# A change to a kernel

A Trainium2 kernel in raw Bass. Each change is traced through the code before it is run; then its result is given, and at the end why.

## The inputs

From the reference program:

~~~python
kernel_name = 'mk_vit_tower_d2_tok_img1024_r4_b76f5e'
~~~

The reference program's inputs, by name, type and shape:

~~~text
x: float32 [64, 3, 96, 96]
L0_tok_W_lin: float32 [256, 768]
L0_tok_b_lin: float32 [256]
L0_tok_class_token: float32 [1, 1, 256]
L0_tok_position_embeddings: float32 [1, 37, 256]
L0_attn_W_up: float32 [256, 256]
L0_attn_b_up: float32 [256]
L0_attn_conv_w: float32 [128, 3]
L0_attn_conv_b: float32 [128]
L0_attn_W_delta: float32 [128, 128]
L0_attn_b_delta: float32 [128]
L0_attn_W_B: float32 [128, 64]
L0_attn_b_B: float32 [64]
L0_attn_W_C: float32 [128, 64]
L0_attn_b_C: float32 [64]
L0_attn_A_log: float32 [128, 64]
L0_attn_D_skip: float32 [128]
L0_attn_W_down: float32 [128, 256]
L0_attn_b_down: float32 [256]
L0_ffn_gate_weight: float32 [8, 256]
L0_ffn_gate_bias: float32 [8]
L0_ffn_up_weights: float32 [8, 128, 256]
L0_ffn_down_weights: float32 [8, 256, 128]
L0_ffn_shared_up_weight: float32 [512, 256]
L0_ffn_shared_down_weight: float32 [256, 512]
L1_attn_W_dq: float32 [256, 64]
L1_attn_W_uq: float32 [64, 256]
L1_attn_W_dkv: float32 [256, 64]
L1_attn_W_uk: float32 [64, 256]
L1_attn_W_uv: float32 [64, 256]
L1_attn_W_o: float32 [256, 256]
L1_ffn_Wr: float32 [256, 8]
L1_ffn_br: float32 [8]
L1_ffn_W1: float32 [8, 256, 512]
L1_ffn_b1: float32 [8, 512]
L1_ffn_W2: float32 [8, 512, 256]
L1_ffn_b2: float32 [8, 256]
~~~

## The kernel

This version passes the check below. Parts that the changes do not touch are left out, as marked.

~~~python
from contextlib import ExitStack
import concourse.bass as bass
from concourse import mybir
P = 128
NI, L = 64, 37
NP = L - 1
T = NI * L
IC = 8
CH = IC * L
NCH = NI // IC
D, HALVES = 256, 2
FK = 6
N = 64
NQ = 4
QI = NI // NQ
QT = QI * L
PAIRS = NI // 2
# ... lines 18 to 20 left out
BLK = 4
NBLK = (L - 1) // BLK
SLOTS = 2 * BLK
# ... lines 24 to 26 left out
THALF = (L + 1) // 2
# ... lines 28 to 36 left out
HEADS, DK = 16, 16
# ... lines 38 to 43 left out
ST = T // P + E8
assert ST % 4 == 2 and ST * P >= (T + E8 * (P - 1)) // P * P
ROW = 2 * D + 2
NR = 5
NOBODY = 1 << 30
F32, BF16, I32 = mybir.dt.float32, mybir.dt.bfloat16, mybir.dt.int32
# ... lines 50 to 52 left out
ds = bass.ds
# ... lines 54 to 58 left out
         ("before", P), ("not_first", E8 * TT), ("tile_ends", TT), ("one8", E8), ("slot_tile", ST),
# ... lines 60 to 75 left out
def bc(ap, axis, n):
    ap = ap.unsqueeze(axis)
    shape = list(ap.shape)
    shape[axis] = n
    return ap.broadcast_to(shape)
def build(nc, small, dense, patches, w_lin, a_rows, up0, dn0, w1, w2, b1, b2, gates_dram, slots,
          rows_dram, delta_dram, h_dram, gate_dram, out):
    with ExitStack() as ctx:
        def sb(name, shape, dt=F32):
            return ctx.enter_context(nc.sbuf_tensor(name, shape, dt))
        def sem(name):
            return ctx.enter_context(nc.semaphore(name))
        RING = SLOTS * STEP
        REST = 16608
        mem = sb("mem", [P, RING + REST])
        AREA = 30720
        def at(off, words, dt=F32):
            v = mem[:, off:off + words]
            return v if dt == F32 else v.bitcast(dt)
        def home(off, words, dt=F32):
            assert off + words <= REST
# ... lines 97 to 103 stand in the diff
        gbc = gflat.rearrange("p (a e t) -> p a e t", a=2, e=E8)
        sq = home(14336, 2 * HALVES * CH).rearrange("p (j k t) -> p j k t", j=2, k=HALVES)
        rstd = home(15520, 2 * CH).rearrange("p (j t) -> p j t", j=2)
# ... lines 107 to 121 left out
        def carve(words, dt=F32):
            v = area[:, a_off[0]:a_off[0] + words]
# ... lines 124 to 149 stand in the diff
        delta_in = [home(4096 + n * 1024, 1024, BF16).rearrange("p (g t) -> p g t", g=P // 8) for n in range(2)]
        dx_in = [home(6144 + n * 1280, 1024, BF16).rearrange("p (m x n) -> p m x n", m=GROUPS, x=4)
# ... lines 152 to 162 stand in the diff
        sright1 = at(18752, T)
# ... lines 164 to 212 left out
        ps = ctx.enter_context(nc.psum_tensor("ps", [P, 8, 512], F32))
        def S(name):
            o, w = AT[name]
            return sm[:, o:o + w]
        def W(name):
            o, w = WAT[name]
            return wd[:, o:o + w]
# ... lines 220 to 233 left out
        LN = {n: sem(f"ln_{n}") for n in ("mean", "centered", "squared", "var", "logvar", "rstd", "normed")}
        LN_FROM = {"scan": 0, "moe0": NCH, "attn": 2 * NCH, "moe1": 3 * NCH}
        up_ps, up_left, up_right = sem("up_ps"), sem("up_left"), sem("up_right")
# ... lines 237 to 243 stand in the diff
        h_out, gate_out, kept_back = sem("h_out"), sem("gate_out"), sem("kept_back")
        zeros_set = sem("zeros_set")
        delta_out, factors_out = sem("delta_out"), sem("factors_out")
# ... lines 247 to 249 left out
        injected, multed, added = sem("injected"), sem("multed"), sem("added")
# ... lines 251 to 265 left out
        empty_set, empty_out, bias_in = sem("empty_set"), sem("empty_out"), sem("bias_in")
# ... lines 267 to 334 left out
        def act_rstd(act, s, c, j, bank):
            act.wait_ge(LN["var"], LN_FROM[s] + c + 1)
            act.wait_ge(LN["normed"], LN_FROM[s] + c + 1)
            nc.scalar.activation(rstd[:, j, :], ps[:, bank, 0:CH], ACT.Ln,
                                 bias=S("eps")).then_inc(LN["logvar"], 1)
            act.wait_ge(LN["logvar"], LN_FROM[s] + c + 3)
            nc.scalar.activation(rstd[:, j, :], rstd[:, j, :], ACT.Exp,
                                 scale=-0.5).then_inc(LN["rstd"], 1)
# ... lines 343 to 348 left out
        def dve_scale(dve, s, c, j):
            dve.wait_ge(LN["rstd"], LN_FROM[s] + c + 1)
            dve.wait_ge(LN["centered"], LN_FROM[s] + c + 3)
            nc.vector.tensor_tensor(xn[:, :, ds(c * CH, CH)], xn[:, :, ds(c * CH, CH)],
                                    bc(rstd[:, j, :], 1, HALVES),
                                    ALU.mult).then_inc(LN["normed"], 1)
        def staged(eng, step, lag):
            first = lag + lag % 2
            for k in range(first):
                step(k, k % 2, lambda d: k >= d)
            with eng.Fori(first // 2, NCH // 2) as i:
                for j in range(2):
# ... lines 361 to 366 stand in the diff
            cols = logit_cols(c)
            n = CH + (TP - T if isinstance(c, int) and c == NCH - 1 else 0)
            pe.wait_ge(LN["normed"], LN_FROM[ln] + c + 3)
# ... lines 370 to 448 left out
            def step(c, cj, on):
                if not on(0):
                    return
                n = pieces(c, nt)
                for j in range(n + 2):
                    if on(1) and j == 5:
                        norm_mean(c - 1)
                    if on(1) and j == 8:
                        pe_var(pe, ln, c - 1, 1 - cj, 0)
                    if j < n:
                        g, b = piece(c, j, nt)
                        pe.wait_ge(s["relu"], g + 1)
                        pe_up(up_w, j * P, ds(c * CH, CH), 5 + b).then_inc(s["up"], 1)
                    if j == 0:
                        pe.wait_ge(s["h"], c + 1)
                    if j >= 2:
                        g, b = piece(c, j - 2, nt)
                        pe.wait_ge(s["hid"], g + 4)
                        for m in range(HALVES):
                            mm = nc.tensor.matmul(ps[:, 1 + 2 * cj + m, 0:CH],
                                                  dn_w[:, j - 2, m * P:(m + 1) * P], hid2[:, b, :],
                                                  start=(j == 2 and n == nt), stop=(j == n + 1),
                                                  skip_group_check=True)
                mm.then_inc(s["down"], 1)
# ... lines 473 to 479 left out
            def step(c, cj, on):
                if not on(0):
                    return
                n = pieces(c, nt)
                for j in range(n):
                    g, b = piece(c, j, nt)
                    act.wait_ge(s["up"], g + 1)
                    act.wait_ge(s["hid"], g + 1)
                    nc.scalar.activation(hid[:, b, :], ps[:, 5 + b, 0:CH],
                                         ACT.Relu).then_inc(s["relu"], 1)
                    if on(1) and j == 6:
                        act_square(act, ln, c - 1, 1 - cj)
                if on(1):
                    act_rstd(act, ln, c - 1, 1 - cj, 0)
# ... lines 494 to 497 left out
            def step(c, cj, on):
                if not on(0):
                    dve_center(dve, ln, c - 1, 0)
                    dve_scale(dve, ln, c - 1, 1 - cj)
                    return
                gates_in = s["gates_in0" if cj == 0 else "gates_in1"]
                start = isinstance(c, int) and c == 0
                if start:
                    dve.wait_ge(s["gates_first"], 16)
                else:
                    dve.wait_ge(gates_in, (c - cj) * 8 + 16)
                for j in range(pieces(c, nt)):
                    if start and j == EF:
                        dve.wait_ge(gates_in, 16)
                    g, b = piece(c, j, nt)
                    dve.wait_ge(s["relu"], g + 4)
                    a = hid[:, b, :]
                    if j < E8:
                        nc.vector.tensor_tensor(hid3[:, b, :], a, gbc[:, cj, j, :],
                                                ALU.mult).then_inc(s["gate1"], 1)
                        dve.wait_ge(s["gate1"], c * E8 + j + 1)
                        factor = hid3[:, b, :]
                    else:
                        factor = a
                    nc.vector.tensor_tensor(hid2[:, b, :], a, factor, ALU.mult).then_inc(s["hid"], 1)
                    if on(1) and j == 5:
                        dve_center(dve, ln, c - 1, 0)
                if on(1):
                    dve_scale(dve, ln, c - 1, 1 - cj)
                dve.wait_ge(s["down"], c + 1)
                cs = ds(c * CH, CH)
                nc.vector.tensor_tensor(hF[:, :, cs], hF[:, :, cs], ps[:, 1 + 2 * cj:3 + 2 * cj, 0:CH],
                                        ALU.add).then_inc(s["h"], 1)
# ... lines 531 to 557 left out
        def paired(buf, c0, n):
            i, q = c0 // PAIRS, c0 % PAIRS
            return buf.rearrange("p (q i l) -> p i q l", i=2, l=L)[:, i, q:q + n, :]
        def images(buf, c0, n):
            return buf.rearrange("p (i l) -> p i l", l=L)[:, c0:c0 + n, :]
# ... lines 563 to 581 left out
        def ring_bank(at_):
# ... lines 583 to 588 stand in the diff
        def _(sp):
            for h in range(2):
                ks = slice(h * FK // 2, (h + 1) * FK // 2)
                sp.dma_start(wl[:, ks, :], w_lin[:, ks, :]).then_inc(lin_in[h], 16)
                sp.dma_start(xin[:, 0, ks, :], patches[0, :, ks, :]).then_inc(
# ... lines 594 to 602 left out
            sp.dma_start(a_abs, a_rows).then_inc(a_in, 16)
# ... lines 604 to 611 stand in the diff
            sp.dma_start(gate_dram[:, 0, :], sright).then_inc(gate_out, 16)
            sp.wait_ge(x_ready, NCH)
            sp.dma_start(gate_dram[:, 1, :], xs).then_inc(gate_out, 16)
            def store_rows(which, r, parts, piece_of):
                _, _, t0, t1 = RANGES[r]
# ... lines 617 to 624 left out
            def store_dx(r):
                store_rows(0, r, dx_part, lambda rows, k0, k1: rows[:, 0:k1 - k0, :])
            def store_delta(r):
                l0, l1, _, _ = RANGES[r]
                for i in range(2):
                    for k0, k1 in TOP_TERMS:
                        sp.dma_start(delta_dram[:, k0:k1, i, l0 * PAIRS:l1 * PAIRS],
                                     delta_part[:, 0:k1 - k0, i, l0:l1, :].rearrange("p k l q -> p k (l q)")
                                     ).then_inc(delta_out, 16)
# ... lines 634 to 640 left out
            def load_inject(t):
# ... lines 642 to 647 left out
                for x in range(8):
# ... lines 649 to 673 stand in the diff
                load_inject(t)
# ... lines 675 to 688 left out
            sp.wait_ge(read_ps, 2 * L)
# ... lines 690 to 699 stand in the diff
            sp.dma_start(b1r, b1.partition_broadcast(P)).then_inc(bias_in, 16)
# ... lines 701 to 713 left out
            for u in range(-2, 0):
                load_rows(ST // 4, u)
        @block.gpsimd
# ... lines 717 to 724 stand in the diff
            nc.gpsimd.tensor_copy(a_part[0], a_abs).then_inc(a_step, 1)
            pool.wait_ge(a_step, 1)
            nc.gpsimd.tensor_tensor(a_abs, a_abs, a_part[0], ALU.subtract).then_inc(a_step, 1)
            pool.wait_ge(a_step, 2)
            nc.gpsimd.tensor_copy(a_part[1], a_abs).then_inc(a_step, 1)
            pool.wait_ge(a_step, 3)
            nc.gpsimd.tensor_tensor(a_abs, a_abs, a_part[1], ALU.subtract).then_inc(a_step, 1)
# ... lines 732 to 742 left out
            for e in range(4):
                for i in range(2):
                    nc.gpsimd.tensor_scalar(a_stat[:, :, e, i * N:(i + 1) * N],
                                            a_term.rearrange("p (g n) -> p g n", g=P // 8),
                                            S("own_row")[:, 2 * e + i:2 * e + i + 1], None,
                                            ALU.mult).then_inc(a_ready, 1)
            pool.wait_ge(up_ps, NCH)
# ... lines 750 to 760 stand in the diff
                                        ALU.subtract).then_inc(b_split, 1)
                pool.wait_ge(b_split, 4 * r + 2)
                nc.gpsimd.tensor_copy(b_part[:, 1, ts, :], b_rest[:, ts, :]).then_inc(b_split, 1)
# ... lines 764 to 770 stand in the diff
                    pool.wait_ge(read_ps, 2 * (t - SLOTS + 1))
                for i in range(2):
                    for r in range(2):
                        w0 = (y_block(t)[1] * 2 + r) * 8
                        nc.gpsimd.tensor_scalar(
                            c_win4[:, t % SLOTS * 2 + r, :, w0:w0 + 8].rearrange(
                                "p j (x i) -> p j x i", i=2)[:, :, :, i],
                            c_all[:, r * 16:r * 16 + 16, t].rearrange("p (j x) -> p j x", j=4),
                            S("c_half")[:, i:i + 1], None, ALU.mult).then_inc(window, 1)
# ... lines 780 to 785 stand in the diff
                for cj in range(2):
                    c = i * 2 + cj
                    pool.wait_ge(k_copied, c + 1)
                    for p in range(4):
                        pool.wait_ge(scores_ps, c * 4 + p + 1)
                        for a in range(2):
                            for im in range(2):
                                t0 = (2 * p + im) * L
# ... lines 794 to 817 left out
        def _(pe):
            ln = "scan"
            def pe_embed(k, j, on):
                def products(m, start=False):
                    for f in range(FK):
# ... lines 823 to 828 left out
                        mm = nc.tensor.matmul(ps[:, 2 * j + m, 0:IC * NP],
                                              wl[:, f, m * P:(m + 1) * P], xin[:, j, f, :],
                                              start=(f == 0), stop=(f == FK - 1))
                    return mm
                if on(0):
# ... lines 834 to 840 stand in the diff
                    pe.wait_ge(consts_set, 2)
# ... lines 842 to 850 stand in the diff
                    pe.wait_ge(LN["normed"], LN_FROM[ln] + c + 3)
                    pe.wait_ge(up_right, c + 1)
                    for m in range(2):
                        for f in range(HALVES):
                            mm = nc.tensor.matmul(ps[:, 6 + m, 0:CH], w_up[:, f, m * P:(m + 1) * P],
                                                  xn[:, f, ds(c * CH, CH)],
# ... lines 857 to 875 stand in the diff
            pe.wait_ge(up_right, NCH + 1)
            for t in range(2 * THALF):
                th, half = t // 2, t % 2
                mm = nc.tensor.matmul(ps[64 * half:64 * half + 64, 4 + th // 8, th % 8 * N:th % 8 * N + N],
# ... lines 880 to 888 stand in the diff
                                      dx3[:, :, min(t, L - 1)], ident, start=True, stop=True)
# ... lines 890 to 916 left out
            def read_state(t, r):
                yb, tp = y_block(t)
# ... lines 919 to 931 left out
            def turn_y(yb):
                at_ = RING_AT["y", yb]
                pe.wait_ge(y_evicted, yb + 1)
                pe.wait_ge(taken, at_ - DECAY_BANKS + 1)
                for x in range(4):
                    mm = nc.tensor.matmul(ps[:, ring_bank(at_), 0:P], y_rows[yb % 2][:, x * P:(x + 1) * P],
                                          S("turn")[:, x * P:(x + 1) * P], start=(x == 0), stop=(x == 3))
                mm.then_inc(made, 1)
            pe.wait_ge(a_ready, 8)
# ... lines 941 to 947 stand in the diff
                                              delta_in[0][64 * r:64 * r + 64, g, :], start=True, stop=True)
# ... lines 949 to 955 stand in the diff
                    if t < L and m % 2 == 0:
# ... lines 957 to 1149 left out
            nc.tensor.matmul(ps[:, 1, 0:TT * E8], S("before"), onehot, start=True, stop=True)
# ... lines 1151 to 1212 left out
        def _(act):
# ... lines 1214 to 1216 left out
            act.sem_inc(LN["logvar"], 2)
# ... lines 1218 to 1221 left out
            def act_embed(k, j, on):
                if on(1):
                    act_square(act, ln, k - 1, 1 - j)
                if on(2):
                    c = k - 2
                    act.wait_ge(up_ps, c + 1)
                    nc.scalar.activation(leftp[:, ds(c * IC, IC), 2:L + 2],
                                         ps[:, 6, 0:CH].rearrange("p (i l) -> p i l", i=IC),
# ... lines 1230 to 1290 stand in the diff
                nc.scalar.activation(decay_slots[b % 2][:, :, 4 * k:4 * k + 4],
                                     ps[:, ring_bank(at_), :].rearrange("p (e t) -> p t e", e=4),
                                     ACT.Exp).then_inc(taken, 1)
            def evict_rows(yb):
                act.wait_ge(read_ps, 4 * yb + 2)
                if yb >= 2:
                    act.wait_ge(made, RING_AT["y", yb - 2] + 1)
                nc.scalar.activation(y_rows[yb % 2], ps[:, Y_BANK, :], ACT.Copy).then_inc(y_evicted, 1)
            def copy_y(yb):
                at_ = RING_AT["y", yb]
                act.wait_ge(made, at_ + 1)
                got = ps[:, ring_bank(at_), 0:P].rearrange("p (i l) -> p i l", i=NI)
                n = 1 if yb == 0 else 2
                nc.scalar.activation(y3[:, :, max(2 * yb - 1, 0):2 * yb + 1], got[:, :, 2 - n:2],
                                     ACT.Copy).then_inc(taken, 1)
            def copy_grown(t, m):
                for half in range(2):
                    act.wait_ge(grown, 4 * t + m - 1 + half + 1)
                    quad = 2 * m + half
# ... lines 1310 to 1318 stand in the diff
                for m in range(GROUPS):
# ... lines 1320 to 1325 left out
                    for b, k in quads_made(t, m) if t < L else []:
                        if k == 0:
                            act.wait_ge(read_ps, 2 * (BLK * (b - 1) + 1))
                            act.wait_ge(multed, 2 * (BLK * (b - 1) + 1))
                            act.wait_ge(seeded, 4 * (BLK * (b - 1) + 1))
# ... lines 1331 to 1336 stand in the diff
            def act_down(k, j, on):
# ... lines 1338 to 1358 left out
            def act_queries(c, cj):
                act.wait_ge(q_ps, c + 1)
                nc.scalar.activation(qT[cj], ps[:, 6:8, 0:CH], ACT.Copy,
                                     scale=DK ** -0.5).then_inc(q_copied, 1)
# ... lines 1363 to 1451 left out
        def _(dve):
# ... lines 1453 to 1459 left out
            for m in range(HALVES):
# ... lines 1461 to 1463 left out
                nc.vector.tensor_tensor(posb[:, m, 0:1], pos[:, 0:1], S("cls")[:, m:m + 1],
                                        ALU.add).then_inc(pos_ready, 1)
# ... lines 1466 to 1469 left out
            dve.sem_inc(embedded, 4)
            ln = "scan"
            dve.sem_inc(LN["centered"], 2)
# ... lines 1473 to 1478 stand in the diff
                    dve.wait_ge(embedded_ps, k + 1)
                    for m in range(HALVES):
# ... lines 1481 to 1488 stand in the diff
                    dve.wait_ge(up_left, c + 1)
                    nc.vector.tensor_scalar(cv[:, images, :], leftp[:, images, 0:L], w[:, 0:1],
                                            S("conv_b"), ALU.mult, ALU.add).then_inc(conv_step, 1)
                    for s_ in (1, 2):
                        dve.wait_ge(conv_step, c * 3 + s_)
# ... lines 1494 to 1506 stand in the diff
                dve.wait_ge(b_ps, k + 1)
                for i in range(2):
                    got = ps[:, 4 + k, 0:n * N].rearrange("p (t n) -> p t n", t=n)
                    rest = b_rest[:, 8 * k:8 * k + n, i * N:(i + 1) * N]
# ... lines 1511 to 1544 stand in the diff
                if m == 0 and (t - 1) % BLK == 0:
# ... lines 1546 to 1549 left out
                nc.vector.tensor_tensor(now[:, gs], now[:, gs], before[:, gs], ALU.mult).then_inc(multed, 1)
# ... lines 1551 to 1800 left out
    of = np.concatenate([np.arange(KG * DK) // DK, np.arange(KG)])
# ... lines 1802 to 1805 left out
    jj, half, r, own_x, i = np.unravel_index(row, (4, 2, 2, 4, 2))
# ... lines 1807 to 1863 left out
    slots = nc.dram_tensor("slots", (ST * P, ROW), F32, kind="Internal").ap()
# ... lines 1865 to 1870 left out
    got = run_bass_kernel_spmd(nc, [arrays], core_ids=[0]).results[0]["out_h"]
    return got.reshape(NI, L, D)
~~~

## The check

Each version is built for the chip and then run in the instruction-level simulator with its race detector on. The run must end, and the outputs must be finite and agree with the reference within bounds. A version can fail by a data race, a semaphore race, a deadlock, NaN or inf, wrong values, a read of memory that it has not written, or a refusal by the build. The simulator fills memory that was never written with NaN and refuses most reads of bytes that still belong to an earlier tile.

## Change 1, to the kernel above

~~~diff
--- before.py
+++ after.py
@@ -97,7 +97,7 @@
             return at(RING + off, words, dt)
         hT = home(0, HALVES * T).rearrange("p (a i l) -> p a i l", a=HALVES, i=NI)
         hF = hT.rearrange("p a i l -> p a (i l)")
-        hT0 = at(16704, HALVES * T).rearrange("p (a i l) -> p a i l", a=HALVES, i=NI)
+        hT0 = at(16416, HALVES * T).rearrange("p (a i l) -> p a i l", a=HALVES, i=NI)
         hF0 = hT0.rearrange("p a i l -> p a (i l)")
         xn = home(4736, HALVES * TP).rearrange("p (a t) -> p a t", a=HALVES)
         gflat = home(9600, 2 * E8 * CH)
@@ -124,26 +124,27 @@
             a_off[0] += words
             assert a_off[0] <= AREA, a_off[0]
             return v if dt == F32 else v.bitcast(dt)
-        xin = at(21440, 2 * FK * IC * NP).rearrange("p (j k n) -> p j k n", j=2, k=FK)
-        wl = at(24896, FK * D).rearrange("p (k d) -> p k d", k=FK)
-        empty = at(27552, ROW)
+        xin = at(21152, 2 * FK * IC * NP).rearrange("p (j k n) -> p j k n", j=2, k=FK)
+        wl = at(24608, FK * D).rearrange("p (k d) -> p k d", k=FK)
+        empty = at(29504, ROW)
         leftp = at(0, NI * (L + 2)).rearrange("p (i l) -> p i l", i=NI)
         cv = at(2496, T).rearrange("p (i l) -> p i l", i=NI)
         cvF = cv.rearrange("p i l -> p (i l)")
         sright = at(4864, T)
         xs = at(7232, T)
-        dz = at(9600, T)
-        dx = dz
+        dx = at(9600, T)
         delta = at(11968, T)
-        a_abs = at(9600, P // 8 * N)
-        a_part = [at(10624 + k * P // 16 * N, P // 16 * N, BF16) for k in range(3)]
-        a_term = at(12160, P // 16 * N, BF16)
-        b_rest = at(0, THALF * P).rearrange("p (t n) -> p t n", t=THALF)
-        dx_rest = at(2432, THALF * P).rearrange("p (t n) -> p t n", t=THALF)
-        delta_rest = at(14336, T).rearrange("p (i l q) -> p i l q", i=2, l=L)
-        dx_part = at(16704, 3 * THALF * P // 2, BF16).rearrange("p (k t n) -> p k t n", k=3, t=THALF)
-        b_part = at(20352, 3 * THALF * P // 2, BF16).rearrange("p (k t n) -> p k t n", k=3, t=THALF)
-        delta_part = at(24000, 3 * T // 2, BF16).rearrange("p (k i l q) -> p k i l q", k=3, i=2, l=L)
+        a_abs = home(11168, P // 8 * N)
+        a_part = [home(12192 + k * P // 16 * N, P // 16 * N, BF16) for k in range(3)]
+        a_term = home(13728, P // 16 * N, BF16)
+        sig = at(14336, 4 * CH).rearrange("p (w j t) -> p w j t", w=2, j=2)
+        z_now = at(15520, 2 * CH).rearrange("p (j t) -> p j t", j=2)
+        cut_now = at(16112, CH).rearrange("p (l q) -> p l q", l=L)
+        dx_rest = [home(15584 + n * 512, 512).rearrange("p (t n) -> p t n", t=4) for n in range(2)]
+        dx_part = at(16416, 3 * THALF * P // 2, BF16).rearrange("p (k t n) -> p k t n", k=3, t=THALF)
+        b_part = at(20064, 3 * THALF * P // 2, BF16).rearrange("p (k t n) -> p k t n", k=3, t=THALF)
+        b_rest = at(23712, THALF * P).rearrange("p (t n) -> p t n", t=THALF)
+        delta_part = at(26144, 3 * T // 2, BF16).rearrange("p (k i l q) -> p k i l q", k=3, i=2, l=L)
         slot = [at(n * STEP, STEP) for n in range(SLOTS)]
         decay_slots = [at(n * BLK * STEP, BLK * STEP).rearrange("p (t d) -> p t d", d=P) for n in range(2)]
         a_stat = home(0, 4096, BF16).rearrange("p (g e n) -> p g e n", g=P // 8, e=4)
@@ -152,11 +153,11 @@
                  for n in range(INJ)]
         b_in = [home(6144 + n * 1280 + 1024, 256, BF16).rearrange("p (m n) -> p m n", m=GROUPS)
                 for n in range(INJ)]
-        yF = home(9984, T)
+        yF = home(11168, T)
         y3 = yF.rearrange("p (i l) -> p i l", i=NI)
-        c_win = home(12352, SLOTS * 256)
+        c_win = home(13536, SLOTS * 256)
         c_win4 = c_win.rearrange("p (s j w) -> p s j w", s=2 * SLOTS, j=4)
-        c_all = home(14400, PAIRS * L).rearrange("p (q l) -> p q l", q=PAIRS)
+        c_all = home(9984, PAIRS * L).rearrange("p (q l) -> p q l", q=PAIRS)
         y_rows = [home(15584 + n * 512, 512) for n in range(2)]
         gated = yF
         xs1 = at(16384, T)
@@ -237,7 +238,7 @@
         conv_step, x_ready = sem("conv_step"), sem("x_ready")
         zc_ps, z_copied, c_copied = sem("zc_ps"), sem("z_copied"), sem("c_copied")
         soft_step, delta_ready, dx_ready = sem("soft_step"), sem("delta_ready"), sem("dx_ready")
-        right_ready, soft_abs = sem("right_ready"), sem("soft_abs")
+        right_ready, soft_abs, sig_step = sem("right_ready"), sem("soft_abs"), sem("sig_step")
         a_in, a_exp, a_step, a_ready = sem("a_in"), sem("a_exp"), sem("a_step"), sem("a_ready")
         b_ps, b_biased, b_split = sem("b_ps"), sem("b_biased"), sem("b_split")
         dx_ps, piece_copied, piece_cut = sem("dx_ps"), sem("piece_copied"), sem("piece_cut")
@@ -361,6 +362,10 @@
                     step(i * 2 + j, j, lambda d: True)
             for k in range(NCH, NCH + lag):
                 step(k, k % 2, lambda d: k - d < NCH)
+        LAG = 7
+        def chunks_in_step(step):
+            for k in range(NCH + LAG):
+                step(k, k % 2, lambda d: 0 <= k - d < NCH)
         def logit_cols(c):
             return ds(c * CH, CH + (TP - T if isinstance(c, int) and c == NCH - 1 else 0))
         def pe_logits(pe, s, ln, c, bank, w):
@@ -583,6 +588,9 @@
             return at_ % DECAY_BANKS
         def block_taken(b):
             return RING_AT[b, QUADS - 1] + 1
+        CUTS, DX_CUTS = 2 * NCH, 10
+        def pair_rows(c):
+            return c * IC // PAIRS, slice(c * IC % PAIRS, c * IC % PAIRS + IC)
         RANGES = ((0, 9, 0, 4), (9, L, 4, THALF))
         DX_BANKS = (0, 1, 2, 3, 7)
         @block.sync
@@ -604,8 +612,6 @@
             with sp.Fori(1, NCH // 2) as i:
                 for j in range(2):
                     load_patches(i * 2 + j, j)
-            sp.wait_ge(empty_set, 2)
-            sp.dma_start(slots.rearrange("(t p) w -> p t w", p=P), bc(empty, 1, ST)).then_inc(empty_out, 16)
             sp.wait_ge(embedded, 4 + 2 * NCH)
             sp.dma_start(h_dram, hF0).then_inc(h_out, 16)
             sp.wait_ge(right_ready, NCH)
@@ -649,25 +655,24 @@
                     rows = slice(16 * x, 16 * x + 16)
                     sp.dma_start(dx_in[n][rows, :, x % 4, :], dx_rows[rows]).then_inc(inject_in[n], 16)
                 sp.dma_start(b_in[n], b_rows).then_inc(inject_in[n], 16)
+            sp.wait_ge(piece_cut, CUTS)
+            store_delta(0)
             sp.wait_ge(b_split, 4)
             store_b(0)
-            sp.wait_ge(piece_cut, 3)
-            store_delta(0)
             sp.wait_ge(zeros_set, 4)
             sp.wait_ge(delta_out, 16 * 6)
             load_delta(0)
-            sp.wait_ge(piece_cut, 8)
+            sp.wait_ge(piece_cut, CUTS + 2)
             store_dx(0)
             load_delta(1)
             sp.wait_ge(factors_out, 16 * 12)
             for t in range(INJ):
                 load_inject(t)
-            sp.wait_ge(piece_cut, 6)
             store_delta(1)
+            sp.wait_ge(piece_cut, CUTS + DX_CUTS)
+            store_dx(1)
             sp.wait_ge(b_split, 8)
             store_b(1)
-            sp.wait_ge(piece_cut, 16)
-            store_dx(1)
             for t in range(INJ, L):
                 if t == 8:
                     sp.wait_ge(factors_out, 16 * 24)
@@ -690,10 +695,11 @@
             sp.wait_ge(added, 2 * L)
             sp.dma_start(up0s, up0).then_inc(ffn0_in, 16)
             sp.dma_start(dn0s, dn0).then_inc(ffn0_in, 16)
-            sp.wait_ge(empty_out, 16)
             sp.wait_ge(scan_h, NCH + 2)
             sp.dma_start(w1s, w1).then_inc(ffn1_in, 16)
             sp.dma_start(w2s, w2).then_inc(ffn1_in, 16)
+            sp.wait_ge(empty_set, 2)
+            sp.dma_start(slots.rearrange("(t p) w -> p t w", p=P), bc(empty, 1, ST)).then_inc(empty_out, 16)
             sp_gates(sp, MOE["moe0"])
             sp.wait_ge(attn_h, NCH)
             sp.wait_ge(MOE["moe1"]["logits_turned"], 1)
@@ -717,8 +723,6 @@
         def _(pool):
             nc.gpsimd.memset(ones[:], 1.0 / D).then_inc(consts_set, 1)
             nc.gpsimd.memset(leftp, 0.0).then_inc(consts_set, 1)
-            nc.gpsimd.memset(empty[:, 0:ROW - 1], 0.0).then_inc(empty_set, 1)
-            nc.gpsimd.memset(empty[:, ROW - 1:ROW].bitcast(I32), NOBODY).then_inc(empty_set, 1)
             nc.gpsimd.iota(token[:], pattern=[[P, TT]], base=0, channel_multiplier=1).then_inc(token_set, 1)
             pool.wait_ge(small_in, 16)
             pool.wait_ge(a_exp, 1)
@@ -750,11 +754,14 @@
             for n in range(INJ):
                 nc.gpsimd.memset(dx_in[n], 0.0).then_inc(zeros_set, 1)
             pool.wait_ge(LN["normed"], LN_FROM["scan"] + NCH + 2)
+            pool.wait_ge(a_ready, 8)
             nc.gpsimd.memset(c_win, 0.0).then_inc(zeros_set, 1)
             pool.wait_ge(h_out, 16)
             for r, (_, _, t0, t1) in enumerate(RANGES):
                 ts = slice(t0, t1)
                 pool.wait_ge(b_biased, 2 if r == 0 else 6)
+                if r == 1:
+                    pool.wait_ge(piece_cut, CUTS + DX_CUTS)
                 nc.gpsimd.tensor_copy(b_part[:, 0, ts, :], b_rest[:, ts, :]).then_inc(b_split, 1)
                 pool.wait_ge(b_split, 4 * r + 1)
                 nc.gpsimd.tensor_tensor(b_rest[:, ts, :], b_rest[:, ts, :], b_part[:, 0, ts, :],
@@ -764,7 +771,7 @@
                 pool.wait_ge(b_split, 4 * r + 3)
                 nc.gpsimd.tensor_tensor(b_part[:, 2, ts, :], b_rest[:, ts, :], b_part[:, 1, ts, :],
                                         ALU.subtract).then_inc(b_split, 1)
-            pool.wait_ge(c_copied, NCH + 2)
+            pool.wait_ge(c_copied, NCH)
             pool.wait_ge(zeros_set, 4)
             for t in range(L):
                 if t >= SLOTS:
@@ -780,6 +787,8 @@
             pool.wait_ge(injected, 2 * L)
             pool.wait_ge(grown, 4 * L)
             nc.gpsimd.memset(xn[:, :, T:TP], 0.0).then_inc(zeros_set, 1)
+            nc.gpsimd.memset(empty[:, 0:ROW - 1], 0.0).then_inc(empty_set, 1)
+            nc.gpsimd.memset(empty[:, ROW - 1:ROW].bitcast(I32), NOBODY).then_inc(empty_set, 1)
             mask = S("head_of_row")
             pool.wait_ge(MOE["moe0"]["h"], NCH + 2)
             with pool.Fori(0, NCH // 2) as i:
@@ -834,7 +843,7 @@
                     start = isinstance(k, int) and k == 0
                     if not start:
                         pe.wait_ge(patches_in[j], (k - j) * 8 + 16)
-                    if not isinstance(k, int):
+                    if k >= 2:
                         pe.wait_ge(embedded, k * 2 + 2)
                     products(0, start)
                 if isinstance(k, int) and k == 1:
@@ -842,9 +851,25 @@
                     pe.wait_ge(pos_ready, 6)
                 if on(1):
                     pe.wait_ge(embedded, k * 2 + 4)
+                    if on(5):
+                        pe.wait_ge(z_copied, k - 4)
                     pe_mean(pe, ln, k - 1, 4)
                 if on(0):
                     products(1).then_inc(embedded_ps, 1)
+                if on(4):
+                    c = k - 4
+                    i = pair_rows(c)[0]
+                    pe.wait_ge(x_ready, c + 1)
+                    pe.wait_ge(LN["logvar"], LN_FROM[ln] + min(k - 2, NCH - 1) + 3)
+                    if c >= 1:
+                        pe.wait_ge(c_copied, c)
+                    nc.tensor.matmul(ps[64 * i:64 * i + 64, 5, 0:CH], w_c, paired(xs, c * IC, IC),
+                                     start=True, stop=True)
+                    pe.wait_ge(LN["centered"], LN_FROM[ln] + min(k - 1, NCH - 1) + 3)
+                    if c >= 1:
+                        pe.wait_ge(z_copied, c)
+                    nc.tensor.matmul(ps[:, 4, 0:CH], W("w_delta"), paired(xs, c * IC, IC),
+                                     start=True, stop=True).then_inc(zc_ps, 1)
                 if on(2):
                     c = k - 2
                     pe.wait_ge(dense_in, 16)
@@ -857,19 +882,14 @@
                                                   start=(f == 0), stop=(f == 1))
                     mm.then_inc(up_ps, 1)
                 if on(1):
+                    if on(4):
+                        pe.wait_ge(c_copied, k - 3)
                     pe_var(pe, ln, k - 1, 1 - j, 5)
-            staged(pe, pe_embed, 2)
+            w_b, w_c = W("w_bc")[:, 0:N], W("w_bc")[:, N:2 * N]
+            chunks_in_step(pe_embed)
             pe.wait_ge(embedded, 4 + 2 * NCH)
-            w_b, w_c = W("w_bc")[:, 0:N], W("w_bc")[:, N:2 * N]
-            for c in range(NCH):
-                i = c * 2 // NCH
-                pe.wait_ge(x_ready, c + 1)
-                pe.wait_ge(z_copied, c + 1)
-                nc.tensor.matmul(ps[:, c % 2, 0:CH], W("w_delta"), paired(xs, c * IC, IC),
-                                 start=True, stop=True)
-                pe.wait_ge(c_copied, c + 1)
-                nc.tensor.matmul(ps[64 * i:64 * i + 64, 2 + c % 2, 0:CH], w_c, paired(xs, c * IC, IC),
-                                 start=True, stop=True).then_inc(zc_ps, 1)
+            pe.wait_ge(c_copied, NCH)
+            pe.wait_ge(z_copied, NCH)
             xs3 = xs.rearrange("p (i l) -> p i l", i=NI)
             dx3 = dx.rearrange("p (i l) -> p i l", i=NI)
             pe.wait_ge(LN["normed"], LN_FROM["scan"] + NCH + 2)
@@ -880,9 +900,7 @@
                                       xs3[:, :, min(t, L - 1)], w_b, start=True, stop=True)
                 if t % 16 == 15 or t == L:
                     mm.then_inc(b_ps, 1)
-            pe.wait_ge(dx_ready, NQ)
-            pe.wait_ge(z_copied, NCH + 2)
-            pe.wait_ge(c_copied, NCH + 2)
+            pe.wait_ge(dx_ready, NCH)
             for t in range(2 * THALF):
                 th, half = t // 2, t % 2
                 mm = nc.tensor.matmul(ps[64 * half:64 * half + 64, DX_BANKS[th // 4], th % 4 * P:th % 4 * P + P],
@@ -941,7 +959,7 @@
             pe.wait_ge(delta_loaded[0], 16)
             for k in range(QUADS):
                 if k < DECAY_BANKS:
-                    pe.wait_ge(piece_cut, 6 + 2 * k + 1)
+                    pe.wait_ge(piece_cut, CUTS + 2 * k + 1)
                     g, r = k // 2, k % 2
                     for e in range(4):
                         mm = nc.tensor.matmul(ps[:, k, e * BT:(e + 1) * BT], a_stat[64 * r:64 * r + 64, g, e, :],
@@ -949,7 +967,7 @@
                     mm.then_inc(made, 1)
                 else:
                     make_quad(0, k)
-            pe.wait_ge(piece_cut, 15)
+            pe.wait_ge(piece_cut, CUTS + DX_CUTS - 1)
             pe.wait_ge(b_biased, 6)
             for t in range(L + 1):
                 for m in range(GROUPS):
@@ -1230,61 +1248,66 @@
                                          ACT.Identity, bias=S("b_up")[:, 0:1]).then_inc(up_left, 1)
                     nc.scalar.activation(sright[:, ds(c * CH, CH)], ps[:, 7, 0:CH], ACT.Identity,
                                          bias=S("b_up")[:, 1:2]).then_inc(up_right, 1)
+                if on(5):
+                    c = k - 5
+                    cs = ds(c * CH, CH)
+                    act.wait_ge(soft_abs, c + 1)
+                    nc.scalar.activation(delta[:, cs], delta[:, cs], ACT.Exp).then_inc(soft_step, 1)
+                    act.wait_ge(soft_step, 2 * c + 1)
+                    nc.scalar.activation(delta[:, cs], delta[:, cs], ACT.Ln, bias=1.0).then_inc(soft_step, 1)
+                if on(7):
+                    c = k - 7
+                    i, qs = pair_rows(c)
+                    act.wait_ge(piece_cut, 2 * c + 1)
+                    nc.scalar.activation(delta_part[:, 1, i, :, qs], cut_now, ACT.Copy).then_inc(piece_copied, 1)
+                if on(6):
+                    c = k - 6
+                    i, qs = pair_rows(c)
+                    act.wait_ge(delta_ready, c + 1)
+                    nc.scalar.activation(delta_part[:, 0, i, :, qs],
+                                         delta[:, c * CH:(c + 1) * CH].rearrange("p (q l) -> p l q", q=IC),
+                                         ACT.Copy).then_inc(piece_copied, 1)
+                if on(4):
+                    c = k - 4
+                    i, qs = pair_rows(c)
+                    half = slice(64 * i, 64 * i + 64)
+                    act.wait_ge(zc_ps, c + 1)
+                    nc.scalar.activation(c_all[half, qs, :], ps[half, 5, 0:CH].rearrange("p (q l) -> p q l", q=IC),
+                                         ACT.Identity, bias=S("b_cc")[half]).then_inc(c_copied, 1)
+                    if c >= 2:
+                        act.wait_ge(delta_ready, c - 1)
+                    nc.scalar.activation(z_now[:, c % 2, :], ps[:, 4, 0:CH], ACT.Identity,
+                                         bias=S("b_delta")).then_inc(z_copied, 1)
                 if on(1):
                     act_rstd(act, ln, k - 1, 1 - j, 5)
-            staged(act, act_embed, 2)
-            nc.scalar.preload_act_table(ACT.Silu)
-            def act_silu(k, j, on):
-                if on(0):
-                    act.wait_ge(conv_step, k * 3 + 3)
-                    nc.scalar.activation(paired(xs, k * IC, IC), images(cvF, k * IC, IC),
-                                         ACT.Silu).then_inc(x_ready, 1)
-                if on(1):
-                    c = k - 1
-                    act.wait_ge(zc_ps, c + 1)
-                    nc.scalar.activation(dz[:, ds(c * CH, CH)], ps[:, 1 - j, 0:CH], ACT.Identity,
-                                         bias=S("b_delta")).then_inc(z_copied, 1)
-                    half = slice(64 * (c * 2 // NCH), 64 * (c * 2 // NCH) + 64)
-                    pairs_of = slice(c * IC % PAIRS, c * IC % PAIRS + IC)
-                    nc.scalar.activation(c_all[half, pairs_of, :],
-                                         ps[half, 3 - j, 0:CH].rearrange("p (q l) -> p q l", q=IC),
-                                         ACT.Identity, bias=S("b_cc")[half]).then_inc(c_copied, 1)
-                if on(0):
-                    nc.scalar.activation(sright[:, ds(k * CH, CH)], sright[:, ds(k * CH, CH)],
-                                         ACT.Silu).then_inc(right_ready, 1)
-            act.wait_ge(up_right, NCH + 1)
-            act.sem_inc(z_copied, 2)
-            act.sem_inc(c_copied, 2)
-            act.wait_ge(LN["normed"], LN_FROM["scan"] + NCH + 2)
-            act.wait_ge(a_ready, 8)
-            for k in range(NCH + 1):
-                act_silu(k, k % 2, lambda d: 0 <= k - d < NCH)
-            nc.scalar.preload_act_table_set("natural_log_exp_and_others")
-            act.wait_ge(z_copied, NCH + 2)
-            for q in range(NQ):
-                qs = slice(q * QT, (q + 1) * QT)
-                act.wait_ge(soft_abs, q + 1)
-                nc.scalar.activation(delta[:, qs], delta[:, qs], ACT.Exp).then_inc(soft_step, 1)
-                act.wait_ge(soft_step, 2 * q + 1)
-                nc.scalar.activation(delta[:, qs], delta[:, qs], ACT.Ln, bias=1.0).then_inc(soft_step, 1)
-            delta4 = delta.rearrange("p (i q l) -> p i l q", i=2, q=PAIRS)
-            act.wait_ge(delta_ready, NQ)
+                if on(3):
+                    c = k - 3
+                    cs = slice(c * CH, (c + 1) * CH)
+                    act.wait_ge(conv_step, c * 3 + 3)
+                    act.wait_ge(up_right, c + 2)
+                    if c >= 2:
+                        act.wait_ge(x_ready, c - 1)
+                        act.wait_ge(right_ready, c - 1)
+                    for w_, arg in enumerate((cvF[:, cs], sright[:, cs])):
+                        nc.scalar.activation(sig[:, w_, c % 2, :], arg, ACT.Exp, scale=-1.0).then_inc(sig_step, 1)
+                    for w_ in range(2):
+                        act.wait_ge(sig_step, 6 * c + 1 + w_)
+                        nc.scalar.activation(sig[:, w_, c % 2, :], sig[:, w_, c % 2, :], ACT.Ln,
+                                             bias=1.0).then_inc(sig_step, 1)
+                    for w_ in range(2):
+                        act.wait_ge(sig_step, 6 * c + 3 + w_)
+                        nc.scalar.activation(sig[:, w_, c % 2, :], sig[:, w_, c % 2, :], ACT.Exp,
+                                             scale=-1.0).then_inc(sig_step, 1)
+            chunks_in_step(act_embed)
             act.wait_ge(h_out, 16)
-            for r, (l0, l1, _, _) in enumerate(RANGES):
-                for i in range(2):
-                    nc.scalar.activation(delta_part[:, 0, i, l0:l1, :], delta4[:, i, l0:l1, :],
-                                         ACT.Copy).then_inc(piece_copied, 1)
-                act.wait_ge(piece_cut, 3 * r + 2)
-                nc.scalar.activation(delta_part[:, 1, :, l0:l1, :], delta_rest[:, :, l0:l1, :],
-                                     ACT.Copy).then_inc(piece_copied, 1)
             for k in range(5):
                 ts = slice(4 * k, min(4 * k + 4, THALF))
                 n = (ts.stop - ts.start) * P
                 act.wait_ge(dx_ps, k + 1)
                 nc.scalar.activation(dx_part[:, 0, ts, :].rearrange("p t n -> p (t n)"), ps[:, DX_BANKS[k], 0:n],
                                      ACT.Copy).then_inc(piece_copied, 1)
-                act.wait_ge(piece_cut, 6 + 2 * k + 1)
-                nc.scalar.activation(dx_part[:, 1, ts, :], dx_rest[:, ts, :], ACT.Copy).then_inc(piece_copied, 1)
+                act.wait_ge(piece_cut, CUTS + 2 * k + 1)
+                nc.scalar.activation(dx_part[:, 1, ts, :], dx_rest[k % 2][:, 0:ts.stop - ts.start, :], ACT.Copy).then_inc(piece_copied, 1)
             def exp_quad(b, k):
                 at_ = RING_AT[b, k]
                 act.wait_ge(made, at_ + 1)
@@ -1310,9 +1333,8 @@
                     nc.scalar.activation(slot[slot_of(t)][:, quad * 512:(quad + 1) * 512], ps[:, GROW_BANK + half, :],
                                          ACT.Copy).then_inc(copied, 1)
             act.wait_ge(gate_out, 32)
-            act.wait_ge(dx_ready, NQ)
-            act.wait_ge(piece_cut, 16)
-            act.wait_ge(b_split, 8)
+            act.wait_ge(dx_ready, NCH)
+            act.wait_ge(piece_cut, CUTS + DX_CUTS)
             for k in range(QUADS):
                 exp_quad(0, k)
             for t in range(L + 1):
@@ -1331,6 +1353,7 @@
                             if b == 1:
                                 act.wait_ge(delta_out, 16 * 12)
                                 act.wait_ge(factors_out, 16 * 24)
+                                act.wait_ge(b_split, 8)
                         exp_quad(b, k)
             copy_y(NYB - 1)
             ln = "moe0"
@@ -1473,6 +1496,14 @@
             dve.sem_inc(LN["normed"], 2)
             w = S("conv_w")
             def dve_embed(k, j, on):
+                if on(4):
+                    c = k - 4
+                    dve.wait_ge(sig_step, 6 * c + 6)
+                    nc.vector.tensor_tensor(paired(xs, c * IC, IC), cv[:, c * IC:(c + 1) * IC, :],
+                                            sig[:, 0, c % 2, :].rearrange("p (i l) -> p i l", i=IC),
+                                            ALU.mult).then_inc(x_ready, 1)
+                    nc.vector.tensor_tensor(sright[:, c * CH:(c + 1) * CH], sright[:, c * CH:(c + 1) * CH],
+                                            sig[:, 1, c % 2, :], ALU.mult).then_inc(right_ready, 1)
                 if on(1):
                     dve_center(dve, ln, k - 1, 4)
                 if on(0):
@@ -1481,8 +1512,19 @@
                         nc.vector.tensor_tensor(hT0[:, m, ds(k * IC, IC), 1:L],
                                                 ps[:, 2 * j + m, 0:IC * NP].rearrange("p (i l) -> p i l", i=IC),
                                                 bc(posb[:, m, 1:L], 1, IC), ALU.add).then_inc(embedded, 1)
+                if on(5):
+                    c = k - 5
+                    cs = slice(c * CH, (c + 1) * CH)
+                    dve.wait_ge(soft_step, 2 * c + 2)
+                    nc.vector.scalar_tensor_tensor(out=delta[:, cs], in0=z_now[:, c % 2, :], scalar=0.0,
+                                                   in1=delta[:, cs], op0=ALU.max,
+                                                   op1=ALU.add).then_inc(delta_ready, 1)
                 if on(1):
                     dve_scale(dve, ln, k - 1, 1 - j)
+                if on(5):
+                    dve.wait_ge(delta_ready, c + 1)
+                    nc.vector.tensor_tensor(paired(dx, c * IC, IC), delta[:, cs].rearrange("p (q l) -> p q l", q=IC),
+                                            paired(xs, c * IC, IC), ALU.mult).then_inc(dx_ready, 1)
                 if on(2):
                     c = k - 2
                     images = ds(c * IC, IC)
@@ -1494,13 +1536,28 @@
                         nc.vector.scalar_tensor_tensor(out=cv[:, images, :], in0=leftp[:, images, s_:L + s_],
                                                        scalar=w[:, s_:s_ + 1], in1=cv[:, images, :],
                                                        op0=ALU.mult, op1=ALU.add).then_inc(conv_step, 1)
-            staged(dve, dve_embed, 2)
-            for q in range(NQ):
-                qs = slice(q * QT, (q + 1) * QT)
-                dve.wait_ge(z_copied, (q + 1) * NCH // NQ + 2)
-                nc.vector.scalar_tensor_tensor(out=delta[:, qs], in0=dz[:, qs], scalar=-1.0,
-                                               in1=dz[:, qs], op0=ALU.mult,
-                                               op1=ALU.min).then_inc(soft_abs, 1)
+                if on(7):
+                    c = k - 7
+                    i, qs = pair_rows(c)
+                    dve.wait_ge(piece_copied, 2 * c + 2)
+                    nc.vector.tensor_tensor(delta_part[:, 2, i, :, qs], cut_now, delta_part[:, 1, i, :, qs],
+                                            ALU.subtract).then_inc(piece_cut, 1)
+                if on(6):
+                    c = k - 6
+                    i, qs = pair_rows(c)
+                    dve.wait_ge(piece_copied, 2 * c + 1)
+                    if c >= 1:
+                        dve.wait_ge(piece_cut, 2 * c)
+                    nc.vector.tensor_tensor(cut_now, delta[:, c * CH:(c + 1) * CH].rearrange("p (q l) -> p l q", q=IC),
+                                            delta_part[:, 0, i, :, qs], ALU.subtract).then_inc(piece_cut, 1)
+                if on(4):
+                    c = k - 4
+                    cs = slice(c * CH, (c + 1) * CH)
+                    dve.wait_ge(z_copied, c + 1)
+                    nc.vector.scalar_tensor_tensor(out=delta[:, cs], in0=z_now[:, c % 2, :], scalar=-1.0,
+                                                   in1=z_now[:, c % 2, :], op0=ALU.mult,
+                                                   op1=ALU.min).then_inc(soft_abs, 1)
+            chunks_in_step(dve_embed)
             dve.wait_ge(x_ready, NCH)
             for k in range(3):
                 n = min(8, THALF - 8 * k)
@@ -1511,34 +1568,16 @@
                     nc.vector.scalar_tensor_tensor(out=rest, in0=got, scalar=S("own_half")[:, i:i + 1],
                                                    in1=bc(S("b_b")[:, i * N:(i + 1) * N], 1, n),
                                                    op0=ALU.mult, op1=ALU.add).then_inc(b_biased, 1)
-            for q in range(NQ):
-                qs = slice(q * QT, (q + 1) * QT)
-                dve.wait_ge(soft_step, 2 * q + 2)
-                nc.vector.scalar_tensor_tensor(out=delta[:, qs], in0=dz[:, qs], scalar=0.0,
-                                               in1=delta[:, qs], op0=ALU.max,
-                                               op1=ALU.add).then_inc(delta_ready, 1)
-            dve.wait_ge(delta_ready, NQ)
-            for q in range(NQ):
-                nc.vector.tensor_tensor(paired(dx, q * QI, QI), images(delta, q * QI, QI), paired(xs, q * QI, QI),
-                                        ALU.mult).then_inc(dx_ready, 1)
-            delta4 = delta.rearrange("p (i q l) -> p i l q", i=2, q=PAIRS)
-            for r, (l0, l1, _, _) in enumerate(RANGES):
-                for i in range(2):
-                    dve.wait_ge(piece_copied, 3 * r + i + 1)
-                    nc.vector.tensor_tensor(delta_rest[:, i, l0:l1, :], delta4[:, i, l0:l1, :],
-                                            delta_part[:, 0, i, l0:l1, :], ALU.subtract).then_inc(piece_cut, 1)
-                dve.wait_ge(piece_copied, 3 * r + 3)
-                nc.vector.tensor_tensor(delta_part[:, 2, :, l0:l1, :], delta_rest[:, :, l0:l1, :],
-                                        delta_part[:, 1, :, l0:l1, :], ALU.subtract).then_inc(piece_cut, 1)
             for k in range(5):
                 ts = slice(4 * k, min(4 * k + 4, THALF))
                 n = ts.stop - ts.start
-                dve.wait_ge(piece_copied, 6 + 2 * k + 1)
-                nc.vector.tensor_tensor(dx_rest[:, ts, :],
+                rest = dx_rest[k % 2][:, 0:n, :]
+                dve.wait_ge(piece_copied, CUTS + 2 * k + 1)
+                nc.vector.tensor_tensor(rest,
                                         ps[:, DX_BANKS[k], 0:n * P].rearrange("p (t n) -> p t n", t=n),
                                         dx_part[:, 0, ts, :], ALU.subtract).then_inc(piece_cut, 1)
-                dve.wait_ge(piece_copied, 6 + 2 * k + 2)
-                nc.vector.tensor_tensor(dx_part[:, 2, ts, :], dx_rest[:, ts, :], dx_part[:, 1, ts, :],
+                dve.wait_ge(piece_copied, CUTS + 2 * k + 2)
+                nc.vector.tensor_tensor(dx_part[:, 2, ts, :], rest, dx_part[:, 1, ts, :],
                                         ALU.subtract).then_inc(piece_cut, 1)
             GW = GP * P
             def decay_state(t, m):
~~~

### Trace

1. The hunks in order.
 - hT0 moves to 16416.
 - xin moves to 21152, wl to 24608 and empty to 29504. dz is dropped. a_abs, a_part and a_term go to the home area. sig, z_now, cut_now and a two-slot dx_rest are new; dx_part, b_part, b_rest and delta_part move.
 - yF goes to 11168, c_win to 13536 and c_all to 9984 (home).
 - sig_step is added, then chunks_in_step with LAG 7, then CUTS=16, DX_CUTS=10 and pair_rows.
 - SP: the slots fill moves after the w2s load, its wait on empty_out goes, and the stores are reordered.
 - Pool: the memsets of empty move after the scan. New waits on a_ready and piece_cut appear; c_copied becomes NCH.
 - PE: the c and z matmuls go into the embed pipeline, banks 5 and 4. Waits are renumbered.
 - ACT: SiLU becomes Exp/Ln/Exp; softplus and the delta split join the pipeline; b_split 8 moves to block 1.
 - DVE: the gating multiplies, softplus, dx and delta cuts join the pipeline; dx_rest is double-buffered.

2. Embed-phase memory, in words. xs ends at 9600, dx at 11968, delta at 14336. sig takes 1184, to 15520; z_now 592, to 16112; cut_now 296, to 16408. hT0 is 16416 to 21152, xin (3456) to 24608, wl (1536) to 26144, delta_part (3552) to 29696. These are disjoint. Home: c_all 9984 to 11168, a_abs to 12192, the a_parts to 13728, a_term to 14240, sq at 14336. These are disjoint too, so dropping ACT's a_ready wait is sound: nothing in the pipeline lies on a_abs any more. Names placed in the omitted lines cannot be tested.

3. Does reuse after the embed race? dx_part 16416 to 20064 lies on hT0; ACT first does `act.wait_ge(h_out, 16)`. b_part 20064 to 23712 lies on hT0 and xin; Pool waits h_out and b_biased, and b_biased follows b_ps, hence all PE reads of xin. b_rest 23712 to 26144 lies on xin and wl; DVE writes it after b_ps. c_win 13536 to 15584 lies on a_part[2], a_term, sq and 64 words of rstd; the memset waits for the last normed and `a_ready, 8`. dx_rest lies on rstd and y_rows. Before it, b_ps follows PE's wait on the last normed; after it, ACT waits piece_cut 26 before the quads that lead to evict_rows. All are ordered.

4. Bank 4 holds the mean and z. At step k=5, PE waits z_copied 1, so z of chunk 0 (step 4) has been read before the mean of chunk 4. The z matmul of chunk 1 then waits centered min(4,7)+3=7; centered starts at 2, so 7 is chunk 4. At k=11: centered 10 (chunk 7), and z_copied 7 for c=7. No collision is found.

5. Bank 5 holds var and c. At k=4 the c matmul waits logvar 2+3=5, which is chunk 2 (start 2), the last Ln read there. pe_var of chunk 3 then waits c_copied 1. At k=8: logvar 9 is chunk 6, c_copied 4, then pe_var waits c_copied 5. At k=9: logvar 10, chunk 7. zc_ps sits only on the z matmul; the Trainium skill's TensorE page says MATMULs start and complete in program order, so the c result is covered.

6. Can one step close a cycle? Take k=7. DVE's multiply for chunk 3 needs sig_step 24, from ACT step 6. DVE centers chunk 6 after PE's mean, which needs z_copied 3 from ACT step 6. PE's c and z matmuls need x_ready 4, already issued by DVE in this step. PE's up matmul needs normed of chunk 5, DVE step 6. ACT evicts it, then softplus of chunk 2 needs soft_abs 3 (DVE step 6); its piece copy needs piece_cut 1 (DVE step 6), and the other delta_ready 2 (DVE step 6). ACT then copies c and z, which frees pe_var, and computes rstd. DVE scales, convolves using up_left from this step, cuts, and makes soft_abs 4 after z_copied 4. Every wait points to an earlier step or forward along this chain. At k=14 only the on(7) parts remain. No deadlock.

7. Counters piece_copied and piece_cut. ACT at step 6: copy0 of chunk 0 makes 1. Step 7: copy1 of chunk 0 makes 2, copy0 of chunk 1 makes 3. Chunk c therefore reaches 2c+1 and 2c+2; step 14 makes 16. DVE mirrors it: cut_now of chunk 0 is 1, its third term 2, and chunk 1 waits piece_cut 2 before overwriting cut_now. The third term waited for copy1, so ACT's read is finished as well. The dx pieces run 17 to 26, matching CUTS+2k+1 and PE's 25.

8. sig and z_now slots. Each chunk adds six: Exps 6c+1 and 6c+2, Lns to 6c+4, Exps to 6c+6, with each in-place reader waiting for its writer. Slot c%2 returns after x_ready and right_ready c-1, which is chunk c-2. z_now returns after delta_ready c-1, the last reader of chunk c-2. exp(-ln(1+exp(-x))) is the sigmoid, and x times it is SiLU. The Trainium skill's ScalarE page puts exp and ln in one set.

9. Layout. `paired(xs, c * IC, IC)` yields eight images in image order, so delta keeps (i q l). For c=5, pair_rows gives i=1 and rows 8 to 16, agreeing with 40 images in. cut_now is [P,37,8], like its operands. In DVE's function `c` still holds k-5 at the second on(5) block, since dve_scale does not set it. The local name `images` hides the function of that name, but this body calls only paired.

10. DVE read-after-write: the Trainium skill warns that the drain does not protect it. dx reads delta after `delta_ready, c + 1`; it reads xs through x_ready, PE, z_copied and DVE's wait on z_copied. cv is covered by conv_step into sig_step. dx_rest's second read follows piece_copied, which followed piece_cut. These close.

11. dx_rest slots: k=2 overwrites slot 0 of k=0. DVE has waited for copy 1 of k=0, so ACT's read is done. ACT's copy 0 of k=2 comes after its wait on piece_cut 19, which follows DVE's own second cut of k=0.

12. SP order. store_delta(0) waits piece_cut 16, all of delta_part. store_dx(0) covers rows 0 to 4, complete at 18. store_dx(1) waits 26. Pool's second b split waits 26, which needs PE, ACT and DVE, and through ACT's wait SP's `h_out` store, for which Pool has already waited. ACT delays block 1, words 16384 upward, until delta_out 192, factors_out 384 and b_split 8. Block 0 ends at 16384, so b_rest no longer lies in it. No cycle and no early overwrite.

13. empty, 29504 to 30018, overlaps delta_part's tail and ring slot 7. Pool writes it after injected 2L and grown 4L, long after delta_out 192. The last step is t=36, and reaching it consumes the earlier ring states. SP waits empty_set 2 before the fill. Does anything wait for empty_out before rows are scattered into slots, and does a carved buffer lie on 29504? Those lines are left out; the removed wait stood just before the w1s and w2s loads. This stays a residual risk without a shown fault.

14. The riskiest new access is bank 4, shared by three engines; `pe.wait_ge(z_copied, k - 4)` and the centered wait close it. Counters, aliases and orders agree throughout the printed code, so a pass is expected, with a slots or empty race as the remaining doubt.

Verdict before the run: it passes the check (chance of passing: 79 in 100).

### Result

The version failed with a data race.

~~~text
RaceCondition: Single-core race (core 0)
WRITE(mem) without proper synchronization with prior op READ(mem) that updates delta_out to 128, but this WRITE only waited on delta_out >= 96. The prior op is SDMA packets on HWDGE queue of SP (qSPDynamicHW) engines 0,1,2,3,4,5,6,7,8,9,10,11,12,13,14,15 (#65 on engine 0).
Prior Instruction I-151 :  SP DMACopy out=[dt.bfloat16@delta_rows_set+7392:[[18944, 128], [2368, 3], [1, 896]]] in=[dt.bfloat16@mem_set+52576:[[98752, 128], [2368, 3], [1, 896]]] queue=qSPDynamicHW mode=Copy oob_is_err=True cce_op=AluOpType.bypass single_packet=False ant_dge_precooked=True  update:S[delta_out]+=16
Current Instruction I-9989 : DVE TensorCopy wait:S[injected]>=1 out=[dt.float32@mem_set+28672:[[49376, 128], [1, 1024]]] in=[dt.float32@ps_set+1536:[[4096, 128], [1, 1024]]]  update:S[added]++1
~~~

## Trying a fix

The prior line is SP's store of `delta_part`. Its source, bf16 52576, is word 26288 = 26144 + 144, so `l0` is 9: `store_delta(1)`, raising `delta_out` to 128. Three terms, 1184 words apart, reach word 29104. The current line is DVE's copy at words 28672 to 29696, the first group of slot 7. With `injected` at 1, it is the initial state, t=0. It knows only `delta_out` 96, through `load_delta(0)`. Moving `delta_part` from 24000 to 26144 put its end, 29696, inside slot 7. ACT's wait for 192 guards only the decays of block 1, which come later. DVE must see all twelve stores before its first state write. A wait before `decay_state` supplies that; the other parts written at t=0 lie beyond 29696, so ACT needs none.

~~~diff
--- before.py
+++ after.py
@@ -1580,4 +1580,5 @@
                 nc.vector.tensor_tensor(dx_part[:, 2, ts, :], rest, dx_part[:, 1, ts, :],
                                         ALU.subtract).then_inc(piece_cut, 1)
+            dve.wait_ge(delta_out, 16 * 12)
             GW = GP * P
             def decay_state(t, m):
~~~

DVE waits for 192, the full count of both `store_delta` calls, before it writes any state. By then it has issued all 26 cuts, and SP's printed waits before `store_delta(1)` need only those, Pool's first split and the zero fills, so no cycle appears. `load_delta(1)` and the first `load_inject` calls are partly left out but likely need no state. The main risk is a second fault around the moved `empty` buffer or its late fill of `slots`. Chance of passing: 72 in 100.

The patched version passed the check.

The run confirms that DVE's wait for 192 cures the fault; the patched version was not run on a chip. It gives up any overlap of DVE's first state write with the stores. That this write is state 0 and that ACT needs no wait rest partly on left-out lines. The forecast's "need only those" is false: `sp.wait_ge(factors_out, 16 * 12)` and `sp.wait_ge(delta_out, 16 * 6)` also need SP's own stores to land.

## Why change 1 failed

The deciding rule is on the Trainium skill's DMA page: only the full completion count shows that a DMA is done with its bytes. Before the change `delta_part` ended at 27552, clear of the last slot, so state 0 needed no guard against its stores. `act.wait_ge(delta_out, 16 * 12)` stands only under `if b == 1`, on ACT. A chip could be harmed too: a store could pick up state words as delta terms (not run).

The trace in hindsight. Step 12's "no early overwrite" was false. It rested on "ACT delays block 1, words 16384 upward, until delta_out 192", which holds for ACT's own decay quads but not for every write to those words. Step 13 even noted that `empty` meets "delta_part's tail and ring slot 7", but asked only about `empty`, not about who first writes slot 7.

The printed code hinted at the answer. Block 1's guards wait for `read_ps` and `multed` at `2 * (BLK * (b - 1) + 1)`, that is 2: state 0 read, and its use as `before` in step 1's decays finished. With DVE's `(t - 1) % BLK == 0`, this points to step 1 in slot 0 and state 0 in slot 7, written before block 1's guard. Setting 26144 + 3552 = 29696 against 7 * 4096 = 28672 then shows the overlap.

Step 14's "Counters, aliases and orders agree throughout the printed code" was false for the same reason: nothing ordered DVE's write of state 0 into slot 7 after the stores of `store_delta(1)`. The residual doubt over `empty` was not the reported fault; the patched version leaves `empty` at 29504 and passes.

To carry over. When a buffer still being stored is moved under a ring, list the first write to the shared bytes of each slot it touches, including the initial state just before step 1, and check that this write is ordered after the store's full count, by the writer's own wait or through a chain of waits.
